# A change to a kernel

A Trainium2 kernel in Tile for eight cores. Each change is traced through the code before it is run; then its result is given, and at the end why.

## The inputs

From the reference program:

~~~python
kernel_name = 'mk_flamingo_gated_d1_seqx_r4_92b591'
~~~

The reference program's inputs, by name, type and shape, before any split over the cores:

~~~text
x: bfloat16 [8, 100, 1024]
ctx_4096: bfloat16 [8, 361, 1024]
g_xattn: bfloat16 [1]
g_ffn: bfloat16 [1]
L0_ffn_W_gate: bfloat16 [1024, 8]
L0_ffn_b_gate: bfloat16 [8]
L0_ffn_W_e: bfloat16 [8, 1024, 1024]
L0_ffn_b_e: bfloat16 [8, 1024]
~~~

## The kernel

This version passes the check below.

~~~python
from concourse import bass, mybir
from concourse.libnrt import get_dma_mask_from_physical, logical_to_physical_core_id, PhysicalAddress
from concourse.kernels.custom_comms.operand import DstId, remote_transfer
BF = mybir.dt.bfloat16
F32 = mybir.dt.float32
ALU = mybir.AluOpType
ACT = mybir.ActivationFunctionType
AX = mybir.AxisListType
ALL = ("core_a", "core_b", "hbm")
NT = 100
NK = 361
D = 1024
NE = 8
C = 64
KC = D // 128
KT = ((0, 128), (128, 128), (256, 105))
EPS = 1e-5
HH = D // 2
QS = ((0, 256), (256, 256))
EORD = (0, 2, 4, 6, 1, 3, 5, 7)
EARLY = 8
OVE = [mybir.EngineType.PE, mybir.EngineType.Activation, mybir.EngineType.DVE]
def input_shard_spec():
    return {
        "x": (ALL, None, None),
        "ctx_4096": (ALL, None, None),
        "L0_ffn_W_e": (None, None, "hbm"),
        "L0_ffn_b_e": (None, "hbm"),
    }
def _bits(mask, n, skip=0):
    e = [i for i in range(16) if mask >> i & 1][skip:skip + n]
    assert len(e) == n
    return sum(1 << i for i in e)
class Peers:
    def __init__(self, arm):
        self.rank = arm.logical % NE
        base = arm.logical - self.rank
        self.me = arm.pa
        self.pa = []
        for r in range(NE):
            ph = logical_to_physical_core_id(base + r, arm.pa.node_id, trn_type="TRN2")
            self.pa.append(PhysicalAddress.from_phys(ph))
        assert self.pa[self.rank].phys == arm.pa.phys, (self.pa[self.rank].phys, arm.pa.phys)
    def mask(self, r):
        return get_dma_mask_from_physical(self.me.phys, self.pa[r].phys)
    def id(self, r):
        return DstId(rid=self.pa[r].rid, pnc=self.pa[r].pnc)
def kernel(tc, ins, outs):
    nc = tc.nc
    x, ctx = ins["x"], ins["ctx_4096"]
    Wg, bg = ins["L0_ffn_W_gate"], ins["L0_ffn_b_gate"]
    We, be = ins["L0_ffn_W_e"], ins["L0_ffn_b_e"]
    gx, gf = ins["g_xattn"], ins["g_ffn"]
    out = outs[0]
    with (
        tc.sbuf_pool(name="sb", bufs=1) as sb,
        tc.psum_pool(name="ps", bufs=1) as ps,
    ):
        def T(shape, dt, name):
            return sb.tile(shape, dt, name=name)
        def pm(name="m"):
            return ps.tile([128, 512], F32, tag="m", bufs=4, name=name)
        def pa(shape, name, dt=BF):
            return ps.tile(shape, dt, tag="ta", bufs=2, name=name)
        def pd(shape, name, dt=BF):
            return ps.tile(shape, dt, tag="td", bufs=2, name=name)
        xn_m = T([NT, D], BF, "xn_m")
        pk_m = T([NT, 2, NE], BF, "pk_m")
        x1h = T([NT, 2, HH], F32, "x1h")
        og = [[T([NT, 4, 2, w], BF, f"og{q}{b}") for b in range(2)] for q, (o, w) in enumerate(QS)]
        with tc.collective(
            replica_groups=[list(range(NE))],
            shared_outs=[xn_m[:], pk_m[:], x1h[:]] + [g[:] for gs in og for g in gs], sems=8,
        ) as cc:
            s_xn, s_pk, s_x1 = cc.sems[0:3]
            s_g0 = cc.sems[3]
            s_g = [cc.sems[4:6], cc.sems[6:8]]
            with tc.manual_schedule(engines={mybir.EngineType.PE, mybir.EngineType.Activation, mybir.EngineType.DVE, mybir.EngineType.SP}):
                x_sb = T([NT, D], BF, "x_sb")
                ctx_sb = T([128, 3, D + 18], BF, "ctx_sb")
                w_sb = T([128, NE, KC, HH], BF, "w_sb")
                wg_sb = T([128, KC, 9], BF, "wg_sb")
                b_sb = T([128, NE, HH], BF, "b_sb")
                be_sb = T([128, HH], BF, "be_sb")
                sm = T([128, 16], BF, "sm")
                gate = T([1, 16], BF, "gate")
                ones = T([128, 512], BF, "ones")
                pk = T([NT, 2, NE], BF, "pk")
                wt = T([128, 1], F32, "wt")
                nc.vector.memset(wt[:], 0.0)
                nc.vector.memset(ones[:], 1.0)
                nc.vector.memset(wg_sb[:, :, 8:9], 1.0)
                nc.scalar.activation(wt[:], wt[:], ACT.Exp)
                nc.sync.dma_start(out=ctx_sb[:, 0, 0:D], in_=ctx[0, 0:128, :])
                nc.scalar.dma_start(out=x_sb[:], in_=x[0])
                for t, (o, n) in enumerate(KT):
                    if t:
                        nc.sync.dma_start(out=ctx_sb[:n, t, 0:D], in_=ctx[0, o:o + n, :])
                nc.sync.dma_start(out=wg_sb[:, :, 0:8], in_=Wg[:, :].rearrange("(p k) e -> p k e", k=KC))
                nc.sync.dma_start(out=sm[:, 0:1], in_=gx[:].unsqueeze(0).broadcast_to([128, 1]))
                nc.sync.dma_start(out=sm[:, 1:2], in_=gf[:].unsqueeze(0).broadcast_to([128, 1]))
                nc.sync.dma_start(out=sm[:, 8:16], in_=bg[:].unsqueeze(0).broadcast_to([128, NE]))
                def load_w(q, e):
                    o, w = QS[q]
                    nc.sync.dma_start(
                        out=w_sb[:, e, :, o:o + w], in_=We[e, :, o:o + w].rearrange("(p k) h -> p k h", k=KC)
                    )
                for e in EORD[:EARLY]:
                    load_w(0, e)
                def warm(n):
                    m = pd([128, 512], "warm", F32)
                    for _ in range(n):
                        nc.tensor.matmul(m[:], ones[:, 0:128], ones[:], start=True, stop=True)
                ident = T([128, 128], BF, "ident")
                upper = T([128, 128], BF, "upper")
                iot = T([NT, NE, C], BF, "iot")
                nc.gpsimd.affine_select(ident[:], ones[:, 0:128], pattern=[[1, 128]], compare_op=ALU.is_equal, fill=0.0, base=0, channel_multiplier=-1)
                nc.gpsimd.affine_select(upper[:], ones[:, 0:128], pattern=[[1, 128]], compare_op=ALU.is_gt, fill=0.0, base=0, channel_multiplier=-1)
                mhalf = T([128, 1], F32, "mhalf")
                nc.gpsimd.memset(mhalf[:], -0.5)
                nc.gpsimd.iota(iot[:], pattern=[[0, NE], [1, C]], base=-128, channel_multiplier=0, allow_small_or_imprecise_dtypes=True)
                tieb = T([NT, NE], F32, "tieb")
                nc.gpsimd.iota(tieb[:], pattern=[[1, NE]], base=0, channel_multiplier=0, allow_small_or_imprecise_dtypes=True)
                nc.gpsimd.memset(be_sb[:], 0.0)
                ctxT = T([128, KC, 384], BF, "ctxT")
                nc.gpsimd.tensor_copy(ctxT[:, :, NK:NK + NE], wg_sb[:, :, 0:8])
                def rstd(var, name):
                    r = T([NT, 1], F32, name)
                    nc.gpsimd.tensor_tensor(r[:], var, mhalf[:NT], op=ALU.pow)
                    return r
                xT = T([128, KC, NT], BF, "xT")
                NS = NK + NE
                A, S = pm("A"), pm("S")
                KA = 3
                def flip(dst, src, n, w):
                    v = src.rearrange("q (p k) -> q k p", k=KC)
                    ta = pa([128, KA, 128], "fa")
                    td = pd([128, KC - KA, 128], "fd")
                    for k in range(KC):
                        o = ta[:, k, 0:n] if k < KA else td[:, k - KA, 0:n]
                        nc.tensor.transpose(o, v[:, k], ident[:n, :n])
                    nc.scalar.copy(dst[:, 0:KA], ta[:, :, 0:n])
                    nc.vector.tensor_copy(dst[:, KA:KC], td[:, :, 0:n])
                def ctx_T(t):
                    o, n = KT[t]
                    flip(ctxT[:, :, o:o + n], ctx_sb[:n, t, 0:D], n, D)
                warm(4)
                ctx_T(0)
                flip(xT[:], x_sb[:], NT, D)
                ctx_T(1)
                ctx_T(2)
                G = pm("G")
                for t, (o, n) in enumerate(KT):
                    for k in range(KC):
                        nc.tensor.matmul(G[:n, 12 * t:12 * t + 9], ctxT[:, k, o:o + n], wg_sb[:, k], start=(k == 0), stop=(k == KC - 1))
                    if t == 1:
                        for k in range(KC):
                            nc.tensor.matmul(G[:NT, 56:57], xT[:, k], ones[:, 0:1], start=(k == 0), stop=(k == KC - 1))
                st = T([NT, 2, 6], F32, "st")
                nc.vector.bn_stats(st[:, 0], x_sb[:, 0:512])
                for t, (o, n) in enumerate(KT):
                    nc.vector.tensor_copy(ctx_sb[:n, t, D:D + 9], G[:n, 12 * t:12 * t + 9])
                for t, (o, n) in enumerate(KT):
                    nc.vector.tensor_tensor(ctx_sb[:n, t, D + 9:D + 18], G[:n, 12 * t:12 * t + 9], ctx_sb[:n, t, D:D + 9], op=ALU.subtract)
                nm = T([NT, 1], F32, "nm")
                nc.vector.tensor_scalar(nm[:], G[:NT, 56:57], -1.0 / D, None, op0=ALU.mult)
                nc.vector.bn_stats(st[:, 1], x_sb[:, 512:1024])
                mv = T([NT, 2], F32, "mv")
                nc.vector.bn_aggr(mv[:], st[:])
                ve = T([NT, 1], F32, "ve")
                nc.vector.tensor_scalar(ve[:], mv[:, 1:2], EPS, None, op0=ALU.add)
                rs = rstd(ve[:], "rs")
                def scores(k):
                    nc.tensor.matmul(A[:NT, 0:NS], xT[:, k], ctxT[:, k, 0:NS], start=(k == 0), stop=(k == KC - 1))
                for k in range(5):
                    scores(k)
                for t, (o, n) in enumerate(KT):
                    for v in range(2):
                        c_ = D + 8 + 9 * v
                        nc.tensor.matmul(S[:NT, o:o + n], ctx_sb[:n, t, c_:c_ + 1].broadcast_to([n, NT]), ident[:n, :n], start=(v == 0), stop=(v == 1))
                for k in range(5, KC):
                    scores(k)
                nmS = T([NT, NK], F32, "nmS")
                nc.scalar.activation(nmS[:], S[:NT, 0:NK], ACT.Copy, scale=nm[:])
                th = T([128, 2], F32, "th")
                nc.scalar.activation(th[:], sm[:, 0:2], ACT.Tanh)
                Ac = T([NT, NK], F32, "Ac")
                mx = T([NT, 1], F32, "mx")
                nc.vector.tensor_tensor_reduce(Ac[:], A[:NT, 0:NK], nmS[:], 1.0, -3.0e38, ALU.add, ALU.max, mx[:])
                nb = T([NT, 1], F32, "nb")
                nc.vector.scalar_tensor_tensor(nb[:], mx[:], -1.0, rs[:], op0=ALU.mult, op1=ALU.mult)
                P = T([NT, NK], BF, "P")
                Z = T([NT, 1], F32, "Z")
                nc.scalar.activation(P[:], Ac[:], ACT.Exp, bias=nb[:], scale=rs[:], accum_out=Z[:])
                for k in range(KC):
                    nc.tensor.matmul(G[:NT, 40:48], ones[:, :NT], wg_sb[:, k, 0:8], start=(k == 0), stop=(k == KC - 1))
                warm(4)
                xw = T([NT, NE], F32, "xw")
                sw = T([NT, NE], F32, "sw")
                t2h = T([128, 1], F32, "t2h")
                bb = T([NT, NE], F32, "bb")
                nc.vector.tensor_copy(xw[:], A[:NT, NK:NS])
                nc.vector.scalar_tensor_tensor(bb[:], tieb[:], -1e-6, sm[:NT, 8:16], op0=ALU.mult, op1=ALU.add)
                nc.vector.tensor_scalar(t2h[:], th[:, 1:2], 0.5, None, op0=ALU.mult)
                nc.vector.tensor_copy(sw[:], G[:NT, 40:48])
                PT = T([128, 3, NT], BF, "PT")
                tpa = pa([128, 2, NT], "PTa")
                tpd = pd([128, NT], "PTd")
                for t, (o, n) in enumerate(KT):
                    nc.tensor.transpose(tpa[:n, t] if t < 2 else tpd[:n], P[:, o:o + n], ident[:NT, :NT])
                warm(1)
                nc.scalar.copy(PT[:, 0:2], tpa[:])
                nc.vector.tensor_copy(PT[:KT[2][1], 2], tpd[:KT[2][1]])
                tz = T([NT, 1], F32, "tz")
                nc.vector.reciprocal(tz[:], Z[:])
                nc.vector.tensor_tensor(tz[:], tz[:], th[:NT, 0:1], op=ALU.mult)
                tzd = T([NT, 1], F32, "tzd")
                nc.vector.tensor_scalar(tzd[:], tz[:], 1.0 / D, None, op0=ALU.mult)
                x1 = T([NT, D], F32, "x1")
                sq = T([NT, D], BF, "sq")
                CH = ((0, 256), (256, 384), (640, 384))
                cps = []
                L = pm("L")
                def attend(o, w):
                    m = pm("c")
                    for t, (ko, n) in enumerate(KT):
                        nc.tensor.matmul(m[:NT, 0:w], PT[:n, t], ctx_sb[:n, t, o:o + w], start=(t == 0), stop=(t == 2))
                    cps.append(m)
                attend(*CH[0])
                for t, (o, n) in enumerate(KT):
                    for v in range(2):
                        nc.tensor.matmul(L[:NT, 0:9], PT[:n, t], ctx_sb[:n, t, D + 9 * v:D + 9 * v + 9], start=(t == 0 and v == 0), stop=(t == 2 and v == 1))
                attend(*CH[1])
                attend(*CH[2])
                warm(10)
                nm2 = T([NT, 1], F32, "nm2")
                m2 = T([NT, 1], F32, "m2")
                nm32 = T([NT, 1], F32, "nm32")
                vs = T([NT, 3], F32, "vs")
                for i, (o, w) in enumerate(CH):
                    hs = slice(o, o + w)
                    nc.vector.scalar_tensor_tensor(x1[:, hs], cps[i][:NT, 0:w], tz[:], x_sb[:, hs], op0=ALU.mult, op1=ALU.add)
                    if i == 0:
                        nc.vector.scalar_tensor_tensor(m2[:], L[:NT, 8:9], tzd[:], nm[:], op0=ALU.mult, op1=ALU.subtract)
                        nc.vector.tensor_scalar(nm32[:], m2[:], -1.0 / 32, None, op0=ALU.mult)
                    nc.scalar.activation(sq[:, hs], x1[:, hs], ACT.Square, bias=nm32[:], scale=1.0 / 32, accum_out=vs[:, i:i + 1])
                u = T([NT, NE], F32, "u")
                nc.vector.scalar_tensor_tensor(u[:], L[:NT, 0:8], tz[:], xw[:], op0=ALU.mult, op1=ALU.add)
                nc.vector.tensor_scalar(nm2[:], m2[:], -1.0, None, op0=ALU.mult)
                u2 = T([NT, NE], F32, "u2")
                nc.vector.scalar_tensor_tensor(u2[:], sw[:], nm2[:], u[:], op0=ALU.mult, op1=ALU.add)
                var2 = T([NT, 1], F32, "var2")
                v01 = T([NT, 1], F32, "v01")
                nc.vector.scalar_tensor_tensor(v01[:], vs[:, 0:1], EPS, vs[:, 1:2], op0=ALU.add, op1=ALU.add)
                nc.vector.tensor_tensor(var2[:], v01[:], vs[:, 2:3], op=ALU.add)
                rs2 = rstd(var2[:], "rs2")
                nmr = T([NT, 1], F32, "nmr")
                nc.vector.tensor_tensor(nmr[:], nm2[:], rs2[:], op=ALU.mult)
                xn = T([NT, D], BF, "xn")
                nc.scalar.activation(xn[:, 0:384], x1[:, 0:384], ACT.Identity, bias=nmr[:], scale=rs2[:])
                nc.scalar.activation(xn[:, 384:768], x1[:, 384:768], ACT.Identity, bias=nmr[:], scale=rs2[:])
                lg = T([NT, NE], F32, "lg")
                nc.vector.scalar_tensor_tensor(lg[:], u2[:], rs2[:], bb[:], op0=ALU.mult, op1=ALU.add)
                t8 = T([NT, NE], F32, "t8")
                nc.vector.max(t8[:], lg[:])
                msk = pk[:, 1]
                nc.vector.tensor_scalar(msk, lg[:], t8[:, 1:2], None, op0=ALU.is_ge)
                nc.tensor.matmul(L[:NT, 16:24], upper[:NT, :NT], msk, start=True, stop=True)
                warm(3)
                nc.vector.tensor_scalar(xn[:, 768:1024], x1[:, 768:1024], rs2[:], nmr[:], op0=ALU.mult, op1=ALU.add)
                pos = T([NT, NE], BF, "pos")
                nc.vector.scalar_tensor_tensor(pos[:], msk, -128.0, L[:NT, 16:24], op0=ALU.mult, op1=ALU.add)
                sel = [T([NT, NE, C], BF, "sel_o"), T([NT, NE, C], BF, "sel_m")]
                def make_sel(b, src, r, iot=iot, sel=sel):
                    v = lambda a: a.rearrange("q (j r) c -> q r j c", r=2)[:, r]
                    pr = src.rearrange("q (j r) -> q r j", r=2)[:, r]
                    nc.vector.tensor_tensor(v(sel[b][:]), v(iot[:]), pr.unsqueeze(2).broadcast_to([NT, 4, C]), op=ALU.is_equal)
                make_sel(0, pos[:], 0)
                pv = pk[:, 0].rearrange("q (j r) -> q j r", r=2)
                pov = pos[:].rearrange("q (j r) -> q j r", r=2)
                for r in range(2):
                    nc.vector.tensor_copy(pv[:, :, 1 - r], pov[:, :, r])
                make_sel(0, pos[:], 1)
                nc.sync.dma_start(out=gate[:], in_=pk[0:1, :, :].rearrange("q a e -> q (a e)"))
                nc.sync.dma_start(out=b_sb[:], in_=be[:, :].unsqueeze(0).broadcast_to([128, NE, HH]))
                nc.sync.dma_start(out=be_sb[0:NE], in_=be[:, :])
                for e in EORD[EARLY:]:
                    load_w(0, e)
                for q in range(1, len(QS)):
                    for e in EORD:
                        load_w(q, e)
                for arm in tc.SwitchCoreId([mybir.EngineType.Pool], n=512):
                    p = Peers(arm)
                    mate, hb = p.rank ^ 1, p.rank % 2
                    lo8, hi8 = _bits(p.mask(mate), 8), _bits(p.mask(mate), 8, 8)
                    def snd(sem, trs):
                        cc.remote_dma_fused([
                            remote_transfer(dst_ids=[p.id(r)], dma_engine_mask=m, remote_sem=sem.sem, src=s, dst=d)
                            for r, m, s, d in trs
                        ])
                    snd(s_xn, [(mate, lo8 | hi8, xn[:], xn_m[:])])
                    snd(s_pk, [(mate, lo8 | hi8, pk[:], pk_m[:])])
                    snd(s_x1, [
                        (p.rank, lo8, x1[:, HH * hb:HH * hb + HH], x1h[:, 0]),
                        (mate, hi8, x1[:, HH * (1 - hb):HH * (1 - hb) + HH], x1h[:, 1]),
                    ])
                xs = T([128, NE, KC, 128], BF, "xs")
                selT = T([128, 2, 4, NT], BF, "selT")
                mT = T([128, 2, NT], BF, "mT")
                nc.gpsimd.memset(mT[:], 0.0)
                def compact(b, g, kp, dve, sel=sel, xs=xs):
                    src = (xn, xn_m)[b]
                    v = src[:].rearrange("q (p k) -> q k p", k=KC)
                    si = g if b == 0 else 1 - g
                    off = 64 * si
                    sv = sel[b][:].rearrange("q (j r) c -> q r j c", r=2)[:, si]
                    xv_ = xs[:].rearrange("p (j r) k c -> p r k j c", r=2)[:, g]
                    m = pm("xsp")
                    for kk in range(2):
                        nc.tensor.matmul(m[:, 256 * kk:256 * kk + 256], v[:, 2 * kp + kk], sv, start=True, stop=True)
                    d = xv_[:, 2 * kp:2 * kp + 2, :, off:off + 64]
                    s = m[:].rearrange("p (k j c) -> p k j c", k=2, j=4)
                    if dve:
                        nc.vector.tensor_copy(d, s)
                    else:
                        nc.scalar.copy(d, s)
                def sel_T(b):
                    tp = pa([128, 5, NT], "selTp")
                    sv = sel[b][:].rearrange("q (j r) c -> q j (r c)", r=2)
                    for j in range(4):
                        nc.tensor.transpose(tp[:, j], sv[:, j], ident[:NT, :NT])
                    nc.tensor.transpose(tp[:NE, 4], msk if b == 0 else pk_m[:, 1], ident[:NT, :NT])
                    nc.scalar.copy(selT[:, b], tp[:, 0:4])
                    nc.scalar.copy(mT[:NE, b], tp[:NE, 4])
                z = T([128, 2, 4, HH], BF, "z")
                osb = [[T([NT, w], BF, f"osb{q}{b}") for b in range(2)] for q, (o, w) in enumerate(QS)]
                def ffn(q, e):
                    o, w = QS[q]
                    m = pm("y")
                    for k in range(KC):
                        nc.tensor.matmul(m[:, 0:w], xs[:, e, k], w_sb[:, e, k, o:o + w], start=(k == 0), stop=(k == KC - 1))
                    for i in range(2):
                        b = i if e % 2 == 0 else 1 - i
                        r = slice(64 * i, 64 * i + 64)
                        nc.vector.scalar_tensor_tensor(
                            z[r, b, e // 2, o:o + w], b_sb[r, e, o:o + w], -1.0, m[r, 0:w], op0=ALU.mult, op1=ALU.max
                        )
                def combine(q):
                    o, w = QS[q]
                    ms = [pm("o"), pm("o")]
                    for b in range(2):
                        nc.tensor.matmul(ms[b][:NT, 0:w], mT[:, b], be_sb[:, o:o + w], start=True, stop=False)
                        for j in range(3):
                            nc.tensor.matmul(ms[b][:NT, 0:w], selT[:, b, j], z[:, b, j, o:o + w], start=False, stop=False)
                    for b in range(2):
                        nc.tensor.matmul(ms[b][:NT, 0:w], selT[:, b, 3], z[:, b, 3, o:o + w], start=False, stop=True)
                        nc.vector.scalar_tensor_tensor(
                            osb[q][b][:], ms[b][:NT, 0:w], t2h[:NT], x1h[:, b, o:o + w], op0=ALU.mult, op1=ALU.add
                        )
                iot2 = T([NT, NE, C], BF, "iot2")
                nc.gpsimd.iota(iot2[:], pattern=[[0, NE], [1, C]], base=-128 + C, channel_multiplier=0, allow_small_or_imprecise_dtypes=True)
                sel2 = [T([NT, NE, C], BF, "sel2_o"), T([NT, NE, C], BF, "sel2_m")]
                xs2 = T([128, NE, KC, 128], BF, "xs2")
                z2 = T([128, 2, 4, HH], BF, "z2")
                selT2 = T([128, 2, 4, NT], BF, "selT2")
                def overflow():
                    for b, p_ in ((0, pos[:]), (1, pk_m[:, 0])):
                        for r in range(2):
                            make_sel(b, p_, r, iot2, sel2)
                        for g in range(2):
                            for kp in range(4):
                                compact(b, g, kp, kp % 2 == 1, sel2, xs2)
                        tp = pa([128, 4, NT], "selTp2")
                        sv = sel2[b][:].rearrange("q (j r) c -> q j (r c)", r=2)
                        for j in range(4):
                            nc.tensor.transpose(tp[:, j], sv[:, j], ident[:NT, :NT])
                        nc.scalar.copy(selT2[:, b], tp[:])
                    for e in range(NE):
                        m = pm("y2")
                        for k in range(KC):
                            nc.tensor.matmul(m[:], xs2[:, e, k], w_sb[:, e, k], start=(k == 0), stop=(k == KC - 1))
                        t = T([128, HH], F32, f"t2_{e}")
                        nc.vector.tensor_tensor(t[:], m[:], b_sb[:, e], op=ALU.add)
                        for i in range(2):
                            b = i if e % 2 == 0 else 1 - i
                            r = slice(64 * i, 64 * i + 64)
                            nc.vector.tensor_scalar(z2[r, b, e // 2], t[r], 0.0, None, op0=ALU.max)
                    for b in range(2):
                        m = pm("o2")
                        for j in range(4):
                            nc.tensor.matmul(m[:NT], selT2[:, b, j], z2[:, b, j], start=(j == 0), stop=(j == 3))
                        nc.vector.scalar_tensor_tensor(x1h[:, b], m[:NT], t2h[:NT], x1h[:, b], op0=ALU.mult, op1=ALU.add)
                for kp in range(4):
                    compact(0, 0, kp, kp == 1)
                warm(2)
                cc.wait_inc(s_pk, 16, acquire=[pk_m[:]])
                cc.wait_inc(s_xn, 16, acquire=[xn_m[:]])
                make_sel(1, pk_m[:, 0], 1)
                for kp in range(4):
                    compact(1, 0, kp, kp % 2 == 0)
                make_sel(1, pk_m[:, 0], 0)
                compact(0, 1, 0, False)
                compact(0, 1, 1, True)
                cn = pd([128, 16], "cn", F32)
                nc.tensor.matmul(cn[:, 0:8], ones[:NT, 0:128], msk, start=True, stop=True)
                nc.tensor.matmul(cn[:, 8:16], ones[:NT, 0:128], pk_m[:, 1], start=True, stop=True)
                cmx = T([128, 1], F32, "cmx")
                nc.vector.reduce_max(cmx[:], cn[:], axis=AX.X)
                flg = T([128, 1], mybir.dt.int32, "flg")
                nc.vector.tensor_scalar(flg[:], cmx[:], float(C), None, op0=ALU.is_gt)
                ffn(0, EORD[0])
                compact(0, 1, 2, False)
                compact(0, 1, 3, False)
                compact(1, 1, 0, False)
                ffn(0, EORD[1])
                compact(1, 1, 1, True)
                compact(1, 1, 2, False)
                compact(1, 1, 3, False)
                ffn(0, EORD[2])
                sel_T(0)
                ffn(0, EORD[3])
                sel_T(1)
                cc.wait_inc(s_x1, 16, acquire=[x1h[:]])
                for e in EORD[4:]:
                    ffn(0, e)
                ov = nc.values_load(flg[0:1, 0:1], engines=OVE, min_val=0, max_val=1)
                with tc.If(ov > 0):
                    overflow()
                ffn(1, EORD[0])
                combine(0)
                for e in EORD[1:]:
                    ffn(1, e)
                combine(1)
            def og_ap(o, w, b, s0, n, bp):
                base = out[:, :, :]
                NB = NT * D
                off, st = (0, NB + HH) if b == 0 else (HH, NB - HH)
                return bass.AP(base.tensor, base.offset + 2 * s0 * NB + off + bp * st + o, [[D, NT], [2 * NB, n], [1, w]])
            for arm in tc.SwitchCoreId([mybir.EngineType.Pool, mybir.EngineType.SP, mybir.EngineType.Activation], n=512):
                p = Peers(arm)
                hb, s4, far = p.rank % 2, p.rank // 2, p.rank // 4
                m0 = p.mask(0)
                for q in range(2):
                    for b in range(2):
                        cc.remote_dma_fused([
                            remote_transfer(dst_ids=[p.id(0)], dma_engine_mask=m0,
                                            remote_sem=(s_g[b][far] if q else s_g0).sem, src=osb[q][b][:],
                                            dst=og[q][b][:, s4, b ^ hb])
                        ])
                if p.rank == 0:
                    o, w = QS[0]
                    cc.wait_inc(s_g0, 2 * (4 * 16 + 4 * 8), acquire=[g[:] for g in og[0]])
                    for b in range(2):
                        for bp in range(2):
                            nc.sync.dma_start(out=og_ap(o, w, b, 0, 4, bp), in_=og[0][b][:, :, bp])
                    o, w = QS[1]
                    q0, q1 = nc.sync, nc.scalar
                    for b in range(2):
                        cc.wait_inc(s_g[b][0], 4 * 16, acquire=[og[1][b][:, 0:2]])
                        cc.wait_inc(s_g[b][1], 4 * 8, acquire=[og[1][b][:, 2:4]])
                        for bp in range(2):
                            (q0, q1)[bp].dma_start(out=og_ap(o, w, b, 0, 4, bp), in_=og[1][b][:, :, bp])
~~~

## The check

Each version is built for the chip and then run in the instruction-level simulator with its race detector on. The run must end, and the outputs must be finite and agree with the reference within bounds. A version can fail by a data race, a semaphore race, a deadlock, NaN or inf, wrong values, a read of memory that it has not written, or a refusal by the build. The simulator fills memory that was never written with NaN and refuses most reads of bytes that still belong to an earlier tile. Tile gives a tile its slot at its first write; tiles of one tag take their slots in the order in which the code first writes them, while other ready work may be reordered; a deadlock over slots is found when the kernel is built.

## Change 1, to the kernel above

~~~diff
--- before.py
+++ after.py
@@ -16,9 +16,9 @@
 KT = ((0, 128), (128, 128), (256, 105))
 EPS = 1e-5
 HH = D // 2
-QS = ((0, 256), (256, 256))
+QS = ((0, 384), (384, 128))
 EORD = (0, 2, 4, 6, 1, 3, 5, 7)
-EARLY = 8
+EARLY = 5
 OVE = [mybir.EngineType.PE, mybir.EngineType.Activation, mybir.EngineType.DVE]
 def input_shard_spec():
     return {
@@ -67,14 +67,18 @@
         xn_m = T([NT, D], BF, "xn_m")
         pk_m = T([NT, 2, NE], BF, "pk_m")
         x1h = T([NT, 2, HH], F32, "x1h")
-        og = [[T([NT, 4, 2, w], BF, f"og{q}{b}") for b in range(2)] for q, (o, w) in enumerate(QS)]
+        W0, W1 = QS[0][1], QS[1][1]
+        og = [T([NT, 4, 2, W0], BF, f"og0{b}") for b in range(2)]
+        og1 = T([NT, NE, 2, W1], BF, "og1")
         with tc.collective(
             replica_groups=[list(range(NE))],
-            shared_outs=[xn_m[:], pk_m[:], x1h[:]] + [g[:] for gs in og for g in gs], sems=8,
+            shared_outs=[xn_m[:], pk_m[:], x1h[:]] + [g[:] for g in og] + [og1[:]], sems=6,
         ) as cc:
             s_xn, s_pk, s_x1 = cc.sems[0:3]
             s_g0 = cc.sems[3]
-            s_g = [cc.sems[4:6], cc.sems[6:8]]
+            s_g1 = cc.sems[4:6]
+            odd = nc.sync.partition_id() % 2
+            src_off = [odd * W1, W0 - odd * W0]
             with tc.manual_schedule(engines={mybir.EngineType.PE, mybir.EngineType.Activation, mybir.EngineType.DVE, mybir.EngineType.SP}):
                 x_sb = T([NT, D], BF, "x_sb")
                 ctx_sb = T([128, 3, D + 18], BF, "ctx_sb")
@@ -89,6 +93,7 @@
                 wt = T([128, 1], F32, "wt")
                 nc.vector.memset(wt[:], 0.0)
                 nc.vector.memset(ones[:], 1.0)
+                nc.gpsimd.memset(be_sb[:], 0.0)
                 nc.vector.memset(wg_sb[:, :, 8:9], 1.0)
                 nc.scalar.activation(wt[:], wt[:], ACT.Exp)
                 nc.sync.dma_start(out=ctx_sb[:, 0, 0:D], in_=ctx[0, 0:128, :])
@@ -100,10 +105,13 @@
                 nc.sync.dma_start(out=sm[:, 0:1], in_=gx[:].unsqueeze(0).broadcast_to([128, 1]))
                 nc.sync.dma_start(out=sm[:, 1:2], in_=gf[:].unsqueeze(0).broadcast_to([128, 1]))
                 nc.sync.dma_start(out=sm[:, 8:16], in_=bg[:].unsqueeze(0).broadcast_to([128, NE]))
+                for q, (o, w) in enumerate(QS):
+                    nc.sync.dma_start(out=be_sb[0:NE, o:o + w], in_=be[:, bass.ds(src_off[q], w)])
                 def load_w(q, e):
                     o, w = QS[q]
                     nc.sync.dma_start(
-                        out=w_sb[:, e, :, o:o + w], in_=We[e, :, o:o + w].rearrange("(p k) h -> p k h", k=KC)
+                        out=w_sb[:, e, :, o:o + w],
+                        in_=We[e, :, bass.ds(src_off[q], w)].rearrange("(p k) h -> p k h", k=KC),
                     )
                 for e in EORD[:EARLY]:
                     load_w(0, e)
@@ -111,17 +119,22 @@
                     m = pd([128, 512], "warm", F32)
                     for _ in range(n):
                         nc.tensor.matmul(m[:], ones[:, 0:128], ones[:], start=True, stop=True)
+                def bcast(e, dve=False):
+                    m = pd([128, 512], "bb", F32)
+                    nc.tensor.matmul(m[:], ident[:, e:e + 1].broadcast_to([128, 128]), be_sb[:], start=True, stop=True)
+                    (nc.vector.tensor_copy if dve else nc.scalar.copy)(b_sb[:, e], m[:])
                 ident = T([128, 128], BF, "ident")
                 upper = T([128, 128], BF, "upper")
                 iot = T([NT, NE, C], BF, "iot")
                 nc.gpsimd.affine_select(ident[:], ones[:, 0:128], pattern=[[1, 128]], compare_op=ALU.is_equal, fill=0.0, base=0, channel_multiplier=-1)
                 nc.gpsimd.affine_select(upper[:], ones[:, 0:128], pattern=[[1, 128]], compare_op=ALU.is_gt, fill=0.0, base=0, channel_multiplier=-1)
+                negc = T([128, 1], F32, "negc")
+                nc.gpsimd.memset(negc[:], -float(C))
                 mhalf = T([128, 1], F32, "mhalf")
                 nc.gpsimd.memset(mhalf[:], -0.5)
                 nc.gpsimd.iota(iot[:], pattern=[[0, NE], [1, C]], base=-128, channel_multiplier=0, allow_small_or_imprecise_dtypes=True)
                 tieb = T([NT, NE], F32, "tieb")
                 nc.gpsimd.iota(tieb[:], pattern=[[1, NE]], base=0, channel_multiplier=0, allow_small_or_imprecise_dtypes=True)
-                nc.gpsimd.memset(be_sb[:], 0.0)
                 ctxT = T([128, KC, 384], BF, "ctxT")
                 nc.gpsimd.tensor_copy(ctxT[:, :, NK:NK + NE], wg_sb[:, :, 0:8])
                 def rstd(var, name):
@@ -180,21 +193,22 @@
                         nc.tensor.matmul(S[:NT, o:o + n], ctx_sb[:n, t, c_:c_ + 1].broadcast_to([n, NT]), ident[:n, :n], start=(v == 0), stop=(v == 1))
                 for k in range(5, KC):
                     scores(k)
+                th = T([128, 2], F32, "th")
+                nc.scalar.activation(th[:], sm[:, 0:2], ACT.Tanh)
                 nmS = T([NT, NK], F32, "nmS")
                 nc.scalar.activation(nmS[:], S[:NT, 0:NK], ACT.Copy, scale=nm[:])
-                th = T([128, 2], F32, "th")
-                nc.scalar.activation(th[:], sm[:, 0:2], ACT.Tanh)
                 Ac = T([NT, NK], F32, "Ac")
                 mx = T([NT, 1], F32, "mx")
                 nc.vector.tensor_tensor_reduce(Ac[:], A[:NT, 0:NK], nmS[:], 1.0, -3.0e38, ALU.add, ALU.max, mx[:])
                 nb = T([NT, 1], F32, "nb")
                 nc.vector.scalar_tensor_tensor(nb[:], mx[:], -1.0, rs[:], op0=ALU.mult, op1=ALU.mult)
+                for k in range(KC):
+                    nc.tensor.matmul(G[:NT, 40:48], ones[:, :NT], wg_sb[:, k, 0:8], start=(k == 0), stop=(k == KC - 1))
+                bcast(0)
                 P = T([NT, NK], BF, "P")
                 Z = T([NT, 1], F32, "Z")
                 nc.scalar.activation(P[:], Ac[:], ACT.Exp, bias=nb[:], scale=rs[:], accum_out=Z[:])
-                for k in range(KC):
-                    nc.tensor.matmul(G[:NT, 40:48], ones[:, :NT], wg_sb[:, k, 0:8], start=(k == 0), stop=(k == KC - 1))
-                warm(4)
+                warm(3)
                 xw = T([NT, NE], F32, "xw")
                 sw = T([NT, NE], F32, "sw")
                 t2h = T([128, 1], F32, "t2h")
@@ -232,7 +246,6 @@
                         nc.tensor.matmul(L[:NT, 0:9], PT[:n, t], ctx_sb[:n, t, D + 9 * v:D + 9 * v + 9], start=(t == 0 and v == 0), stop=(t == 2 and v == 1))
                 attend(*CH[1])
                 attend(*CH[2])
-                warm(10)
                 nm2 = T([NT, 1], F32, "nm2")
                 m2 = T([NT, 1], F32, "m2")
                 nm32 = T([NT, 1], F32, "nm32")
@@ -244,6 +257,9 @@
                         nc.vector.scalar_tensor_tensor(m2[:], L[:NT, 8:9], tzd[:], nm[:], op0=ALU.mult, op1=ALU.subtract)
                         nc.vector.tensor_scalar(nm32[:], m2[:], -1.0 / 32, None, op0=ALU.mult)
                     nc.scalar.activation(sq[:, hs], x1[:, hs], ACT.Square, bias=nm32[:], scale=1.0 / 32, accum_out=vs[:, i:i + 1])
+                warm(5)
+                bcast(2)
+                warm(4)
                 u = T([NT, NE], F32, "u")
                 nc.vector.scalar_tensor_tensor(u[:], L[:NT, 0:8], tz[:], xw[:], op0=ALU.mult, op1=ALU.add)
                 nc.vector.tensor_scalar(nm2[:], m2[:], -1.0, None, op0=ALU.mult)
@@ -257,8 +273,8 @@
                 nmr = T([NT, 1], F32, "nmr")
                 nc.vector.tensor_tensor(nmr[:], nm2[:], rs2[:], op=ALU.mult)
                 xn = T([NT, D], BF, "xn")
-                nc.scalar.activation(xn[:, 0:384], x1[:, 0:384], ACT.Identity, bias=nmr[:], scale=rs2[:])
-                nc.scalar.activation(xn[:, 384:768], x1[:, 384:768], ACT.Identity, bias=nmr[:], scale=rs2[:])
+                nc.scalar.activation(xn[:, 0:512], x1[:, 0:512], ACT.Identity, bias=nmr[:], scale=rs2[:])
+                nc.gpsimd.tensor_scalar(xn[:, 512:768], x1[:, 512:768], rs2[:], nmr[:], op0=ALU.mult, op1=ALU.add)
                 lg = T([NT, NE], F32, "lg")
                 nc.vector.scalar_tensor_tensor(lg[:], u2[:], rs2[:], bb[:], op0=ALU.mult, op1=ALU.add)
                 t8 = T([NT, NE], F32, "t8")
@@ -266,24 +282,25 @@
                 msk = pk[:, 1]
                 nc.vector.tensor_scalar(msk, lg[:], t8[:, 1:2], None, op0=ALU.is_ge)
                 nc.tensor.matmul(L[:NT, 16:24], upper[:NT, :NT], msk, start=True, stop=True)
-                warm(3)
+                warm(1)
+                bcast(4)
+                bcast(6)
                 nc.vector.tensor_scalar(xn[:, 768:1024], x1[:, 768:1024], rs2[:], nmr[:], op0=ALU.mult, op1=ALU.add)
                 pos = T([NT, NE], BF, "pos")
                 nc.vector.scalar_tensor_tensor(pos[:], msk, -128.0, L[:NT, 16:24], op0=ALU.mult, op1=ALU.add)
                 sel = [T([NT, NE, C], BF, "sel_o"), T([NT, NE, C], BF, "sel_m")]
-                def make_sel(b, src, r, iot=iot, sel=sel):
-                    v = lambda a: a.rearrange("q (j r) c -> q r j c", r=2)[:, r]
-                    pr = src.rearrange("q (j r) -> q r j", r=2)[:, r]
-                    nc.vector.tensor_tensor(v(sel[b][:]), v(iot[:]), pr.unsqueeze(2).broadcast_to([NT, 4, C]), op=ALU.is_equal)
-                make_sel(0, pos[:], 0)
+                def make_sel(b, src, g, jh, iot=iot, sel=sel):
+                    r = g if b == 0 else 1 - g
+                    v = lambda a: a.rearrange("q (j r) c -> q r j c", r=2)[:, r, 2 * jh:2 * jh + 2]
+                    pr = src.rearrange("q (j r) -> q r j", r=2)[:, r, 2 * jh:2 * jh + 2]
+                    nc.vector.tensor_tensor(v(sel[b][:]), v(iot[:]), pr.unsqueeze(2).broadcast_to([NT, 2, C]), op=ALU.is_equal)
+                make_sel(0, pos[:], 0, 0)
                 pv = pk[:, 0].rearrange("q (j r) -> q j r", r=2)
                 pov = pos[:].rearrange("q (j r) -> q j r", r=2)
                 for r in range(2):
                     nc.vector.tensor_copy(pv[:, :, 1 - r], pov[:, :, r])
-                make_sel(0, pos[:], 1)
+                make_sel(0, pos[:], 0, 1)
                 nc.sync.dma_start(out=gate[:], in_=pk[0:1, :, :].rearrange("q a e -> q (a e)"))
-                nc.sync.dma_start(out=b_sb[:], in_=be[:, :].unsqueeze(0).broadcast_to([128, NE, HH]))
-                nc.sync.dma_start(out=be_sb[0:NE], in_=be[:, :])
                 for e in EORD[EARLY:]:
                     load_w(0, e)
                 for q in range(1, len(QS)):
@@ -300,26 +317,29 @@
                         ])
                     snd(s_xn, [(mate, lo8 | hi8, xn[:], xn_m[:])])
                     snd(s_pk, [(mate, lo8 | hi8, pk[:], pk_m[:])])
+                    cols = lambda h: ((HH * h + W1 * h, 0, W0), (HH * h + W0 * (1 - h), W0, W1))
+                    lo = [_bits(p.mask(mate), 4, 4 * i) for i in range(4)]
                     snd(s_x1, [
-                        (p.rank, lo8, x1[:, HH * hb:HH * hb + HH], x1h[:, 0]),
-                        (mate, hi8, x1[:, HH * (1 - hb):HH * (1 - hb) + HH], x1h[:, 1]),
+                        (r, lo[2 * b + i], x1[:, g:g + w], x1h[:, b, o:o + w])
+                        for b, (r, h) in enumerate(((p.rank, hb), (mate, 1 - hb)))
+                        for i, (g, o, w) in enumerate(cols(h))
                     ])
                 xs = T([128, NE, KC, 128], BF, "xs")
                 selT = T([128, 2, 4, NT], BF, "selT")
                 mT = T([128, 2, NT], BF, "mT")
                 nc.gpsimd.memset(mT[:], 0.0)
-                def compact(b, g, kp, dve, sel=sel, xs=xs):
+                def compact(b, g, jh, kq, dve, sel=sel, xs=xs):
                     src = (xn, xn_m)[b]
                     v = src[:].rearrange("q (p k) -> q k p", k=KC)
                     si = g if b == 0 else 1 - g
                     off = 64 * si
-                    sv = sel[b][:].rearrange("q (j r) c -> q r j c", r=2)[:, si]
+                    sv = sel[b][:].rearrange("q (j r) c -> q r j c", r=2)[:, si, 2 * jh:2 * jh + 2]
                     xv_ = xs[:].rearrange("p (j r) k c -> p r k j c", r=2)[:, g]
                     m = pm("xsp")
-                    for kk in range(2):
-                        nc.tensor.matmul(m[:, 256 * kk:256 * kk + 256], v[:, 2 * kp + kk], sv, start=True, stop=True)
-                    d = xv_[:, 2 * kp:2 * kp + 2, :, off:off + 64]
-                    s = m[:].rearrange("p (k j c) -> p k j c", k=2, j=4)
+                    for kk in range(4):
+                        nc.tensor.matmul(m[:, 128 * kk:128 * kk + 128], v[:, 4 * kq + kk], sv, start=True, stop=True)
+                    d = xv_[:, 4 * kq:4 * kq + 4, 2 * jh:2 * jh + 2, off:off + 64]
+                    s = m[:].rearrange("p (k j c) -> p k j c", k=4, j=2)
                     if dve:
                         nc.vector.tensor_copy(d, s)
                     else:
@@ -333,29 +353,47 @@
                     nc.scalar.copy(selT[:, b], tp[:, 0:4])
                     nc.scalar.copy(mT[:NE, b], tp[:NE, 4])
                 z = T([128, 2, 4, HH], BF, "z")
-                osb = [[T([NT, w], BF, f"osb{q}{b}") for b in range(2)] for q, (o, w) in enumerate(QS)]
-                def ffn(q, e):
+                osb = [T([NT, W0], BF, f"osb0{b}") for b in range(2)]
+                osb1 = [T([NT, W1], BF, f"osb1{b}") for b in range(2)]
+                def mm(q, e, m=None):
                     o, w = QS[q]
-                    m = pm("y")
+                    m = pm("y") if m is None else m
                     for k in range(KC):
                         nc.tensor.matmul(m[:, 0:w], xs[:, e, k], w_sb[:, e, k, o:o + w], start=(k == 0), stop=(k == KC - 1))
+                    return m
+                def relu(q, e, m):
+                    o, w = QS[q]
                     for i in range(2):
                         b = i if e % 2 == 0 else 1 - i
                         r = slice(64 * i, 64 * i + 64)
                         nc.vector.scalar_tensor_tensor(
                             z[r, b, e // 2, o:o + w], b_sb[r, e, o:o + w], -1.0, m[r, 0:w], op0=ALU.mult, op1=ALU.max
                         )
-                def combine(q):
-                    o, w = QS[q]
+                def ffn(q, e):
+                    relu(q, e, mm(q, e))
+                def add_bias(b):
+                    m = pm("ob")
+                    nc.tensor.matmul(m[:NT], mT[:, b], be_sb[:], start=True, stop=True)
+                    nc.vector.scalar_tensor_tensor(x1h[:, b], m[:NT], t2h[:NT], x1h[:, b], op0=ALU.mult, op1=ALU.add)
+                def combine0():
                     ms = [pm("o"), pm("o")]
                     for b in range(2):
-                        nc.tensor.matmul(ms[b][:NT, 0:w], mT[:, b], be_sb[:, o:o + w], start=True, stop=False)
                         for j in range(3):
-                            nc.tensor.matmul(ms[b][:NT, 0:w], selT[:, b, j], z[:, b, j, o:o + w], start=False, stop=False)
+                            nc.tensor.matmul(ms[b][:NT, 0:W0], selT[:, b, j], z[:, b, j, 0:W0], start=(j == 0), stop=False)
                     for b in range(2):
-                        nc.tensor.matmul(ms[b][:NT, 0:w], selT[:, b, 3], z[:, b, 3, o:o + w], start=False, stop=True)
+                        nc.tensor.matmul(ms[b][:NT, 0:W0], selT[:, b, 3], z[:, b, 3, 0:W0], start=False, stop=True)
                         nc.vector.scalar_tensor_tensor(
-                            osb[q][b][:], ms[b][:NT, 0:w], t2h[:NT], x1h[:, b, o:o + w], op0=ALU.mult, op1=ALU.add
+                            osb[b][:], ms[b][:NT, 0:W0], t2h[:NT], x1h[:, b, 0:W0], op0=ALU.mult, op1=ALU.add
+                        )
+                def combine1():
+                    ms = [pm("o"), pm("o")]
+                    for b in range(2):
+                        for j in range(3):
+                            nc.tensor.matmul(ms[b][:NT, 0:W1], selT[:, b, j], z[:, b, j, W0:HH], start=(j == 0), stop=False)
+                    for b in range(2):
+                        nc.tensor.matmul(ms[b][:NT, 0:W1], selT[:, b, 3], z[:, b, 3, W0:HH], start=False, stop=True)
+                        nc.vector.scalar_tensor_tensor(
+                            osb1[b][:], ms[b][:NT, 0:W1], t2h[:NT], x1h[:, b, W0:HH], op0=ALU.mult, op1=ALU.add
                         )
                 iot2 = T([NT, NE, C], BF, "iot2")
                 nc.gpsimd.iota(iot2[:], pattern=[[0, NE], [1, C]], base=-128 + C, channel_multiplier=0, allow_small_or_imprecise_dtypes=True)
@@ -365,11 +403,13 @@
                 selT2 = T([128, 2, 4, NT], BF, "selT2")
                 def overflow():
                     for b, p_ in ((0, pos[:]), (1, pk_m[:, 0])):
-                        for r in range(2):
-                            make_sel(b, p_, r, iot2, sel2)
                         for g in range(2):
-                            for kp in range(4):
-                                compact(b, g, kp, kp % 2 == 1, sel2, xs2)
+                            for jh in range(2):
+                                make_sel(b, p_, g, jh, iot2, sel2)
+                        for g in range(2):
+                            for jh in range(2):
+                                for kq in range(2):
+                                    compact(b, g, jh, kq, kq == 1, sel2, xs2)
                         tp = pa([128, 4, NT], "selTp2")
                         sv = sel2[b][:].rearrange("q (j r) c -> q j (r c)", r=2)
                         for j in range(4):
@@ -390,73 +430,87 @@
                         for j in range(4):
                             nc.tensor.matmul(m[:NT], selT2[:, b, j], z2[:, b, j], start=(j == 0), stop=(j == 3))
                         nc.vector.scalar_tensor_tensor(x1h[:, b], m[:NT], t2h[:NT], x1h[:, b], op0=ALU.mult, op1=ALU.add)
-                for kp in range(4):
-                    compact(0, 0, kp, kp == 1)
-                warm(2)
+                def two(b, g, jh):
+                    compact(b, g, jh, 0, False)
+                    compact(b, g, jh, 1, True)
+                two(0, 0, 0)
+                make_sel(0, pos[:], 1, 0)
+                make_sel(0, pos[:], 1, 1)
+                two(0, 0, 1)
+                warm(1)
                 cc.wait_inc(s_pk, 16, acquire=[pk_m[:]])
                 cc.wait_inc(s_xn, 16, acquire=[xn_m[:]])
-                make_sel(1, pk_m[:, 0], 1)
-                for kp in range(4):
-                    compact(1, 0, kp, kp % 2 == 0)
-                make_sel(1, pk_m[:, 0], 0)
-                compact(0, 1, 0, False)
-                compact(0, 1, 1, True)
+                make_sel(1, pk_m[:, 0], 0, 0)
+                two(1, 0, 0)
                 cn = pd([128, 16], "cn", F32)
                 nc.tensor.matmul(cn[:, 0:8], ones[:NT, 0:128], msk, start=True, stop=True)
                 nc.tensor.matmul(cn[:, 8:16], ones[:NT, 0:128], pk_m[:, 1], start=True, stop=True)
-                cmx = T([128, 1], F32, "cmx")
-                nc.vector.reduce_max(cmx[:], cn[:], axis=AX.X)
-                flg = T([128, 1], mybir.dt.int32, "flg")
-                nc.vector.tensor_scalar(flg[:], cmx[:], float(C), None, op0=ALU.is_gt)
-                ffn(0, EORD[0])
-                compact(0, 1, 2, False)
-                compact(0, 1, 3, False)
-                compact(1, 1, 0, False)
+                make_sel(1, pk_m[:, 0], 0, 1)
+                m = mm(0, EORD[0])
+                two(1, 0, 1)
+                make_sel(1, pk_m[:, 0], 1, 0)
+                make_sel(1, pk_m[:, 0], 1, 1)
+                relu(0, EORD[0], m)
+                cmx = T([128, 16], F32, "cmx")
+                flg = T([128, 1], F32, "flg")
+                nc.scalar.activation(cmx[:], cn[:], ACT.Relu, bias=negc[:], accum_out=flg[:])
+                bcast(1)
                 ffn(0, EORD[1])
-                compact(1, 1, 1, True)
-                compact(1, 1, 2, False)
-                compact(1, 1, 3, False)
+                two(0, 1, 0)
+                sel_T(0)
                 ffn(0, EORD[2])
-                sel_T(0)
+                two(1, 1, 0)
+                bcast(3)
                 ffn(0, EORD[3])
+                two(0, 1, 1)
+                bcast(5)
+                ffn(0, EORD[4])
+                two(1, 1, 1)
+                bcast(7)
                 sel_T(1)
                 cc.wait_inc(s_x1, 16, acquire=[x1h[:]])
-                for e in EORD[4:]:
-                    ffn(0, e)
-                ov = nc.values_load(flg[0:1, 0:1], engines=OVE, min_val=0, max_val=1)
+                m = mm(0, EORD[5], pd([128, 512], "yo", F32))
+                ov = nc.values_load(flg[0:1, 0:1].bitcast(mybir.dt.int32), engines=OVE, min_val=0)
                 with tc.If(ov > 0):
                     overflow()
+                relu(0, EORD[5], m)
+                ffn(0, EORD[6])
+                add_bias(0)
+                ffn(0, EORD[7])
+                add_bias(1)
                 ffn(1, EORD[0])
-                combine(0)
+                combine0()
                 for e in EORD[1:]:
                     ffn(1, e)
-                combine(1)
-            def og_ap(o, w, b, s0, n, bp):
-                base = out[:, :, :]
-                NB = NT * D
-                off, st = (0, NB + HH) if b == 0 else (HH, NB - HH)
-                return bass.AP(base.tensor, base.offset + 2 * s0 * NB + off + bp * st + o, [[D, NT], [2 * NB, n], [1, w]])
+                combine1()
+            NB = NT * D
+            base = out[:, :, :]
+            def out0(b, bp):
+                hb_ = bp if b == 0 else 1 - bp
+                return bass.AP(base.tensor, base.offset + bp * NB + (HH + W1) * hb_, [[D, NT], [2 * NB, 4], [1, W0]])
+            def out1(dd):
+                return out[4 * dd:4 * dd + 4, :, W0:W0 + 2 * W1].rearrange("b q h -> q b h")
             for arm in tc.SwitchCoreId([mybir.EngineType.Pool, mybir.EngineType.SP, mybir.EngineType.Activation], n=512):
                 p = Peers(arm)
                 hb, s4, far = p.rank % 2, p.rank // 2, p.rank // 4
                 m0 = p.mask(0)
-                for q in range(2):
-                    for b in range(2):
-                        cc.remote_dma_fused([
-                            remote_transfer(dst_ids=[p.id(0)], dma_engine_mask=m0,
-                                            remote_sem=(s_g[b][far] if q else s_g0).sem, src=osb[q][b][:],
-                                            dst=og[q][b][:, s4, b ^ hb])
-                        ])
+                for b in range(2):
+                    cc.remote_dma_fused([
+                        remote_transfer(dst_ids=[p.id(0)], dma_engine_mask=m0, remote_sem=s_g0.sem,
+                                        src=osb[b][:], dst=og[b][:, s4, b ^ hb])
+                    ])
+                for b in range(2):
+                    cc.remote_dma_fused([
+                        remote_transfer(dst_ids=[p.id(0)], dma_engine_mask=m0, remote_sem=s_g1[far].sem,
+                                        src=osb1[b][:], dst=og1[:, p.rank ^ b, hb])
+                    ])
                 if p.rank == 0:
-                    o, w = QS[0]
-                    cc.wait_inc(s_g0, 2 * (4 * 16 + 4 * 8), acquire=[g[:] for g in og[0]])
+                    cc.wait_inc(s_g0, 2 * (4 * 16 + 4 * 8), acquire=[g[:] for g in og])
                     for b in range(2):
                         for bp in range(2):
-                            nc.sync.dma_start(out=og_ap(o, w, b, 0, 4, bp), in_=og[0][b][:, :, bp])
-                    o, w = QS[1]
-                    q0, q1 = nc.sync, nc.scalar
-                    for b in range(2):
-                        cc.wait_inc(s_g[b][0], 4 * 16, acquire=[og[1][b][:, 0:2]])
-                        cc.wait_inc(s_g[b][1], 4 * 8, acquire=[og[1][b][:, 2:4]])
-                        for bp in range(2):
-                            (q0, q1)[bp].dma_start(out=og_ap(o, w, b, 0, 4, bp), in_=og[1][b][:, :, bp])
+                            nc.sync.dma_start(out=out0(b, bp), in_=og[b][:, :, bp])
+                    for dd in range(2):
+                        cc.wait_inc(s_g1[dd], 2 * 4 * (8 if dd else 16), acquire=[og1[:, 4 * dd:4 * dd + 4]])
+                        (nc.scalar if dd else nc.sync).dma_start(
+                            out=out1(dd), in_=og1[:, 4 * dd:4 * dd + 4].rearrange("q b r h -> q b (r h)")
+                        )
~~~

### Trace

1. The hunks in order.
 - `QS` becomes 384+128 and `EARLY` 5.
 - `og` is two tiles of 384 columns plus `og1` `[NT, NE, 2, 128]`. `sems=6`; `s_g1` is `cc.sems[4:6]`; `odd` and `src_off` are register values.
 - The `be_sb` memset moves up. Two DMAs fill `be_sb[0:NE]`, and `load_w` reads at `src_off[q]`.
 - `bcast` (tag `td`) replaces the `b_sb` DMA; `negc` is new; `th` moves.
 - `warm` counts change. A Pool `tensor_scalar` writes `xn[:, 512:768]`.
 - `make_sel` and `compact` take `jh`, with `kq` of 4 matmuls.
 - `s_x1` has four transfers of 4 engines each.
 - `ffn` splits into `mm` and `relu`; `add_bias`, `combine0` and `combine1` are new.
 - The flag is an activation with `accum_out`, read through a bitcast.
 - The order of the tail and the output stores change.

2. Does the column permutation agree everywhere? With odd=0, `src_off` = [0, 384]: local columns are shard columns 0..511 in order. With odd=1, it is [128, 0]: local 0..383 is shard 128..511, local 384..511 is shard 0..127. Both reads stay within 512 columns. `cols(0)` gives (0,0,384),(384,384,128). `cols(1)` gives (640,0,384),(512,384,128), which is 512 plus the odd order. The residual matches the weights, and the mate's transfer uses `1 - hb`, the receiver's half. `be_sb` uses the same `src_off`, so `b_sb` agrees too.

3. Do the outputs land correctly? Rank 3, b=0: hb=1, s4=1, and `og[0][:, 1, 1]` is batch 3. `out0(0, 1)` has hb_=1: offset NB+640, step 2·NB, slot 1 gives batch 3, columns 640..1023. Rank 3, b=1: `og[1][:, 1, 0]` is batch 2, hb_ = 1-0 = 1, again 640. For `og1`, rank 3 writes batches 3 and 2 at half 1. `out1` covers columns 384..639: half 0 is 384..511 and half 1 is 512..639, exactly the local tails. The regions 0..383, 384..639 and 640..1023 tile the row with no overlap.

4. Are the semaphore counts right? For `s_x1`, a receiver gets 4+4 from itself and 4+4 from its mate, 16, as the wait asks; `_bits(mask, 4, 4*i)` for i up to 3 uses 16 bits, which the old code already demanded. `s_g0` keeps 2·(64+32)=192. `s_g1[0]` gets 4 ranks × 2 transfers × 16 = 128 and waits for 2·4·16 = 128; `s_g1[1]` gets 4·2·8 = 64 and waits for 64. Ranks 0..3 write only batches 0..3, since rank^1 stays within the half, so each acquire names the bytes its semaphore covers.

5. Is `b_sb[:, e]` written before each read? `bcast(e)` has lhsT[k, m] = ident[k, e], so the output is `be_sb[e, n]` on all 128 partitions; rows 8..127 are zero from the Pool memset, which precedes the DMAs. The output is 512 fp32, one bank. Experts 0, 2, 4, 6 are filled before the tail, 1 before `ffn(0, EORD[1])`, 3 before `EORD[3]`, 5 before `EORD[4]`, 7 before `sel_T(1)`. The earliest reads are 0,2,4,6,1,3,5,7 in `EORD`, each behind its fill. `bcast` names `ident` in a closure, and it is called only after `ident` is assigned.

6. Is every `xs` block written before `mm`? Expert e needs g=e%2 and jh=(e//2)//2, from both b. Expert 0 and 2: `two(0,0,0)` and `two(1,0,0)`, before `mm(0, EORD[0])`. Expert 4 and 6: `two(0,0,1)`, `two(1,0,1)`, before `EORD[2]`. Expert 1 and 3: `two(0,1,0)`, `two(1,1,0)`, before `EORD[4]`. Expert 5 and 7: jh=1, before `EORD[5]`. Each selector precedes its use: with b=1, `make_sel` and `compact` both take 1-g. `sel_T(0)` follows all four own selectors, and `sel_T(1)` all four mate ones. In `compact`, 4·128 = 512 columns fill the tile and (k=4, j=2, c=64) matches the destination; kq=1 covers k 4..7.

7. Can slots deadlock? Tags take 4+2+2 banks, eight. In `m`, the held `m` of expert 0 leaves three slots for `two(1, 0, 1)`, which copies out on ACT and DVE before the `relu`; no copy waits for that `relu`. In `td`, the order is cn, bb(1), bb(3), bb(5), bb(7), yo. `cn` is read by ACT before `bcast(1)`, and each `bb` is read at once. "yo" is held across the `If`, but `overflow` allocates only `m` and `ta`. Its `relu` comes straight after. No cycle appears.

8. Does the flag work? `cn` has all 16 columns written by two matmuls; by the Trainium skill's PSUM page the second one's start clears bits in the bank, not data, so the first result stands. Relu(count-64) summed is 0.0 when no expert overflows, bits 0; a positive sum is a positive int32. `negc` is written by Pool. `accum_out` into an fp32 column is the same form as `vs`. The reduction runs on ACT before `values_load`, which waits on the tile.

9. Is the combine still right? The bias matmul moved into `add_bias`, which adds t2h·(mask·be) to `x1h` after the `s_x1` wait and before `combine0`. In both combines j=0 now starts the group. The two groups are in different banks. `mT` is zero outside `:NE` and filled by both `sel_T` calls. DVE reads one PSUM tensor per instruction.

10. Is the Pool operand legal? `nc.gpsimd.tensor_scalar` touches only SBUF (`x1`, `rs2`, `nmr`, `xn`), and the Trainium skill's GPSIMD page forbids only PSUM. The three pieces 0..511, 512..767, 768..1023 cover `xn` before the sends.

11. Space: `og` plus `og1` is 12288+4096 = 16384 bytes, equal to the old four tiles; `osb` is unchanged; the rest grows by a few small columns.

12. Remaining doubt: `W0 - odd * W0` through `bass.ds`, and whether its range is bounded by the builder; the builder's arithmetic is not printed, so no fault can rest on it. The parity agrees with `p.rank % 2` if the partition id is the logical rank.

13. The riskiest new access is the split `s_x1` transfer into permuted columns of `x1h`; it is closed by `cols(h)` together with the count 4·4 = 16. No printed line leads to a failure, so the forecast is a pass.

Verdict before the run: it passes the check (chance of passing: 82 in 100).

### Result

The version passed the check.

## Why change 1 passed

A near version deadlocked:

~~~text
concourse.bass_interp.DeadlockException: Deadlock detected!
Tile xsp_2197 (needed by I-2192, BassTileConditionalBlock from kernel.py::474) is waiting for a slot of tag 'm' of pool 'ps' (bufs=4); only 1 of that tag's slots is held (by y_2175), but this control-flow block can't start until as many are free as its body uses.
If the tiles on a line above must be live at the same time, raise bufs= for their tag or give some of them another tag.
Core 0, ins I-2425, InstTensorScalarPtr from kernel.py::369 deadlocked waiting for instruction I-2192, BassTileConditionalBlock from kernel.py::474 to start in instruction I-2425
[cut]
~~~

From that version to this one:

~~~diff
--- before.py
+++ after.py
@@ -356,7 +356,7 @@
                 osb = [T([NT, W0], BF, f"osb0{b}") for b in range(2)]
                 osb1 = [T([NT, W1], BF, f"osb1{b}") for b in range(2)]
-                def mm(q, e):
+                def mm(q, e, m=None):
                     o, w = QS[q]
-                    m = pm("y")
+                    m = pm("y") if m is None else m
                     for k in range(KC):
                         nc.tensor.matmul(m[:, 0:w], xs[:, e, k], w_sb[:, e, k, o:o + w], start=(k == 0), stop=(k == KC - 1))
@@ -469,6 +469,6 @@
                 bcast(7)
                 sel_T(1)
-                cc.wait_inc(s_x1, 8, acquire=[x1h[:]])
-                m = mm(0, EORD[5])
+                cc.wait_inc(s_x1, 16, acquire=[x1h[:]])
+                m = mm(0, EORD[5], pd([128, 512], "yo", F32))
                 ov = nc.values_load(flg[0:1, 0:1].bitcast(mybir.dt.int32), engines=OVE, min_val=0)
                 with tc.If(ov > 0):
~~~

The place most easily broken is the PSUM tile that stays live across `with tc.If(ov > 0):`. Expert `EORD[5]` is multiplied before the block and its `relu` comes after it, so its tile holds a slot while the block starts. The body of `overflow()` allocates `pm("xsp")`, `pm("y2")` and `pm("o2")`, all tag `m` with `bufs=4`.

The near version called `mm(0, EORD[5])`, so the tile was `pm("y")`. Its message says that `xsp` waits for tag `m`, that one slot is held by `y_2175`, and that the block cannot start until as many slots are free as its body uses. The `relu`, likely the `InstTensorScalarPtr` named, waits for the block, and it is what would release that slot.

Here `pd([128, 512], "yo", F32)` puts the tile on tag `td`, which `overflow()` never uses: its other PSUM tile is `pa`, tag `ta`. The rule is the message's.

The same hunk restores `s_x1` to 16, which the four transfers of 4 engines reach: 8 from the rank itself and 8 from its mate. The printed message does not concern that count.

On a chip. No chip run of this version is shown, and a pass in the simulator leaves that open.

The trace in hindsight. The forecast was right. Step 7 decided it: `overflow` allocates "only `m` and `ta`", while "yo" sits in `td`. It did not state the rule that a block needs the slots its body allocates free before it starts; the run of the near version supplies that.

Step 7 is false in "`td`, the order is cn, bb(1), bb(3), bb(5), bb(7), yo" only as a full list: `warm(1)` before `cn` and the earlier `warm` and `bcast` tiles are `td` too; the conclusion stands.

The result settles for the simulator step 12's doubt over `bass.ds` with `W0 - odd * W0`, which rested on builder behaviour not printed. Whether a run took the `If` is not shown.

To carry over. When a change moves a PSUM tile's last read past a `tc.If`, check that its tag is not one the block's body allocates, or that beside it as many of the tag's slots are free as the body allocates, since the block starts only when the slots its body allocates are free.
